# A change to a kernel

A Trainium2 kernel in raw Bass. Each change is traced through the code before it is run; then its result is given, and at the end why.

## The inputs

The reference program's inputs, by name, type and shape:

~~~text
x: float32 [32, 64, 128]
ctx_1024: float32 [32, 64, 128]
L0_xattn_Wq: float32 [128, 128]
L0_xattn_bq: float32 [128]
L0_xattn_Wk: float32 [128, 128]
L0_xattn_bk: float32 [128]
L0_xattn_Wv: float32 [128, 128]
L0_xattn_bv: float32 [128]
L0_xattn_Wo: float32 [128, 128]
L0_xattn_bo: float32 [128]
L0_ffn_w_gate: float32 [128, 8]
L0_ffn_w_g: float32 [8, 128, 176]
L0_ffn_w_u: float32 [8, 128, 176]
L0_ffn_w_d: float32 [8, 176, 128]
L1_xattn_Wq: float32 [128, 128]
L1_xattn_bq: float32 [128]
L1_xattn_Wk: float32 [128, 128]
L1_xattn_bk: float32 [128]
L1_xattn_Wv: float32 [128, 128]
L1_xattn_bv: float32 [128]
L1_xattn_Wo: float32 [128, 128]
L1_xattn_bo: float32 [128]
L1_ffn_gate_w: float32 [128, 8]
L1_ffn_W1: float32 [8, 128, 512]
L1_ffn_b1: float32 [8, 512]
L1_ffn_W2: float32 [8, 512, 128]
L1_ffn_b2: float32 [8, 128]
~~~

## The kernel

This version passes the check below. Parts that the changes do not touch are left out, as marked.

~~~python
from contextlib import ExitStack
import numpy as np
import concourse.bass as bass
from concourse import mybir
F32 = mybir.dt.float32
F16 = mybir.dt.float16
BF16 = mybir.dt.bfloat16
U32 = mybir.dt.uint32
ALU = mybir.AluOpType
ACT = mybir.ActivationFunctionType
AX = mybir.AxisListType
P = 128
# ... lines 13 to 17 left out
PAIRS = HEADS // 2
QUADS = 4
QUAD = HEADS // QUADS
HALF = HEADS * SEQ // 2
VW = HD + 1
EXPERTS = 8
M0 = 176
M1 = 512
HID0 = EXPERTS * M0
STEPS0 = HID0 // P
STEPS1 = M1 // P
G = 4
EPS = 1e-5
WSCALE = 1024.0
ASCALE = 16.0
HI_ROW, LO_ROW, HI2_ROW = 0, 32, 64
def positive_wait(eng, sem, value):
    if not isinstance(value, int) or value > 0:
        eng.wait_ge(sem, value)
def build(nc, a, out):
    tokens = a["x"].shape[0] * a["x"].shape[1]
    TILES = tokens // P
    GROUPS = TILES // G
    GT = G * P
    with ExitStack() as ctx:
# ... lines 43 to 47 left out
        mv = sb("mean_var", [P, TILES, 2], F32)
# ... lines 49 to 64 left out
        cols = sb("cols", [P, P], F32)
        N_B1 = EXPERTS * STEPS1
        bias16 = sb("bias16", [P, 6], F32)
        bv_cols = sb("bv_cols", [P, 2, 2, 64], F16)
# ... lines 69 to 74 left out
        identb = sb("identb", [P, P], BF16)
        minus_ones = sb("minus_ones", [P, HALF], BF16)
# ... lines 77 to 94 left out
        w_stage0 = [w12_flat[:, :].bitcast(F32)[:, n * HID0:(n + 1) * HID0] for n in range(3)]
# ... lines 96 to 109 left out
        pT = carve([2, 2, PAIRS, P], F16)
        p_f = carve([2, 4 * P], F32)
        mx = carve([2, HEADS], F32)
        m_cols = carve([2, P], BF16)
        m_T = carve([2, P], BF16)
# ... lines 115 to 117 left out
        ones_raw = p_f[:, 0, 0:HALF // 2].bitcast(F16)
# ... lines 119 to 138 left out
        comb16 = carve([TILES, P], F16)
        ps = ctx.enter_context(nc.psum_tensor("ps", [P, 8, 512], F32))
        half_bank = [ps[:, b, :].bitcast(F16) for b in range(8)]
# ... lines 142 to 148 stand in the diff
        A = sems("s_half s_ps mx mh ml mt_ps mt fold ex p_ps p_hi p_f p_lo p_lop o_ps rd on ot_ps ot_hi ot_lo y_ps res", "_a")
        F = [sems("xh xt_ps xt_hi xt_lo lg_ps lg top idx ex pr oh cb c16 ct_ps ct_a ct_d "
                  "up act hi lo down res " + ("t1 gt", "b1 b2_ps b2_r")[l], f"_f{l}") for l in range(2)]
        w_in = [a["L0_ffn_w_g"].rearrange("e d m -> d e m"), a["L0_ffn_w_u"].rearrange("e d m -> d e m"),
                a["L0_ffn_w_d"].rearrange("e m d -> (e m) d").rearrange("(j p) d -> p j d", p=P)]
        w_out = [wg, wu, wd]
# ... lines 155 to 160 stand in the diff
        W_NAMES = [f"L{l}_xattn_W{n}" for l in range(2) for n in "qkvo"]
        def alive(t):
            return not isinstance(t, int) or 0 <= t < TILES
        def value_parts(j, h2):
            rows = slice(64 * h2, 64 * h2 + 64)
# ... lines 166 to 170 left out
        def _(sp):
# ... lines 172 to 202 left out
            sp.wait_ge(s["zero"], 4)
            sp.wait_ge(s["ones"], 6)
            place_keys(0, 0)
            for c in range(3):
                sp.dma_start(w_stage0[c].rearrange("p (a b) -> p a b", b=w_in[c].shape[2]), w_in[c]).then_inc(s["ch0_in"], 16)
            sp.dma_start(iota8[:, :], a["iota8"]).then_inc(s["cst"], 16)
            sp.dma_start(expert_rows[:, :], a["expert_rows"]).then_inc(s["cst"], 16)
            def load_chunk(c):
                sp.dma_start(w_stage[:, c % 2, :].rearrange("p (a b) -> p a b", b=chunks[c].shape[2]),
                             chunks[c]).then_inc((s["ch_in0"], s["ch_in1"])[c % 2], 16)
            load_chunk(0)
# ... lines 214 to 220 stand in the diff
            for g in range(GROUPS):
                sp.wait_ge(F[1]["res"], (EXPERTS - 1) * GROUPS + g + 1)
                sp.dma_start(out_dram[:, G * g:G * (g + 1), :], x[:, G * g:G * (g + 1), :]).then_inc(s["out_d"], 16)
            sp.wait_ge(s["out_d"], 16 * GROUPS)
        @block.scalar
        def _(act):
            act.wait_ge(s["ones"], 1)
# ... lines 228 to 230 left out
            def weights_high(l):
                act.wait_ge(s["wt_ps"], l + 1)
                nc.scalar.activation(wq32[:, l, :], ps[:, 6 + l, 0:P], ACT.Copy, scale=ASCALE).then_inc(s["wt_hi"], 1)
                nc.scalar.activation(wT[:, 0, 4 * l + 1:4 * l + 4, :], ps[:, 6 + l, P:4 * P].rearrange("p (a b) -> p a b", a=3),
                                     ACT.Copy, scale=ASCALE).then_inc(s["wt_hi"], 1)
            def keys_high(l, g):
                n = GROUPS * l + g
                act.wait_ge(KV["k_ps"], n + 1)
                nc.scalar.activation(k_T[:, 0, g * GT:(g + 1) * GT], ps[:, 2 + g % 2, :], ACT.Identity,
                                     bias=bias16[:, 3 * l + 1:3 * l + 2]).then_inc(KV["k_hi"], 1)
            def values_high(l, j):
                act.wait_ge(KV["v_ps"], 2 * GROUPS * l + j + 1)
# ... lines 243 to 259 stand in the diff
                    T = TILES * l + t
                    if alive(t + 1):
                        act.wait_ge(q["p_ps"], 2 * T + 3)
# ... lines 263 to 290 stand in the diff
                    step(t)
            def routing_high(q, g):
                act.wait_ge(q["xt_ps"], g + 1)
                nc.scalar.activation(xTa[:, 0, g * GT:(g + 1) * GT], ps[:, xta_bank[g], :], ACT.Copy).then_inc(q["xt_hi"], 1)
            def routing(l):
                q = F[l]
# ... lines 297 to 303 left out
            def experts0():
                q = F[0]
                with act.Fori(0, GROUPS // 2) as i:
                    for k in range(2 * STEPS0 + 1):
                        n = 2 * STEPS0 * i + k
                        if k < 2 * STEPS0:
# ... lines 310 to 312 left out
                            nc.scalar.activation(act_f[:, k % 4, :], ps[:, k % 2, :], ACT.Silu,
                                                 scale=1 / WSCALE).then_inc(q["act"], 1)
# ... lines 315 to 325 left out
            def experts1():
                q = F[1]
                K = GROUPS * STEPS1
                def expert(e):
                    nc.scalar.activation(b1_now[:, :], b1_col[:, e, :], ACT.Copy).then_inc(q["b1"], 1)
                    act.wait_ge(q["b1"], e + 1)
                    for k in range(K):
# ... lines 333 to 335 left out
                        nc.scalar.activation(act_f[:, k % 4, :], ps[:, k % 4, :], ACT.Gelu,
                                             bias=b1_now[:, k % STEPS1:k % STEPS1 + 1], scale=1 / WSCALE).then_inc(q["act"], 1)
                        act.wait_ge(q["act"], n + 1)
                        positive_wait(act, q["down"], n - 3)
                        nc.scalar.activation(hid[:, k % 4, 0, :], act_f[:, k % 4, :], ACT.Copy).then_inc(q["hi"], 1)
# ... lines 341 to 343 left out
            weights_high(0)
            act.wait_ge(s["col_ps"], 1)
            nc.scalar.activation(cols[:, :], ps[:, 5, 0:P], ACT.Copy)
# ... lines 347 to 369 stand in the diff
        @block.gpsimd
        def _(pool):
            nc.gpsimd.memset(minus_half[:, :], -0.5).then_inc(s["zero"], 1)
            nc.gpsimd.memset(vals_flat[:, :].bitcast(F32), 0.0).then_inc(s["zero"], 1)
            nc.gpsimd.memset(bv_cols[:, :, :, :].rearrange("p l i c -> p (l i c)").bitcast(F32), 0.0).then_inc(s["zero"], 1)
            nc.gpsimd.memset(keys[:, 1, :, :].rearrange("p j k -> p (j k)").bitcast(F32), 0.0).then_inc(s["zero"], 1)
            nc.gpsimd.memset(comb16.rearrange("p t c -> p (t c)").bitcast(F32), 0.0).then_inc(s["zero"], 1)
            def rstds(t, width, n, slot=0):
                pool.wait_ge(s["agg"], n + width)
                nc.gpsimd.tensor_tensor(mv[:, bass.ds(t, width), :], mv_now[:, slot:slot + width, :],
                                        zero_eps[:, :].unsqueeze(1).broadcast_to([P, width, 2]), ALU.add).then_inc(s["ag"], width)
                pool.wait_ge(s["ag"], n + width)
                nc.gpsimd.tensor_tensor(rstd[:, bass.ds(t, width)], mv[:, bass.ds(t, width), 1:2].rearrange("p a o -> p (a o)"),
                                        minus_half[:, 0:1].broadcast_to([P, width]), ALU.pow).then_inc(s["rs"], width)
            def queries_normalise(l, g):
                positive_wait(pool, KV["xt_ps"], GROUPS * l + g - 1)
                pool.wait_ge(s["rs"], 2 * l * TILES + G * (g + 1))
                for t in range(G * g, G * g + G):
                    nc.gpsimd.tensor_scalar(fx[:, g % 2, (t % G) * P:(t % G + 1) * P], x[:, t, :], mv[:, t, 0:1], rstd[:, t:t + 1],
                                            ALU.subtract, ALU.mult).then_inc(KV["xh"], 1)
            def attention(l):
                q = A
                def step(t):
                    T = TILES * l + t
                    if alive(t + 1):
                        pool.wait_ge(q["p_f"], T + 2)
                        pool.wait_ge(q["p_hi"], 2 * T + 4)
# ... lines 397 to 405 stand in the diff
            for g in range(GROUPS):
                rstds(G * g, G, G * g)
                queries_normalise(0, g)
            attention(0)
            pool.wait_ge(s["rs"], 2 * TILES)
            q = F[0]
# ... lines 412 to 425 left out
        def _(dve):
            def carry_wait():
                nc.vector.tensor_copy(wait_carrier[:, 1:2], wait_carrier[:, 0:1])
            def spread(t, slot):
                nc.vector.bn_stats(stats[:, slot, :], x[:, t, :]).then_inc(s["st"], 1)
            def mean_var(slot):
                nc.vector.bn_aggr(mv_now[:, slot, :], stats[:, slot, :]).then_inc(s["agg"], 1)
# ... lines 433 to 442 left out
            def weights_low(l):
                dve.wait_ge(s["wt_hi"], 2 * l + 2)
                nc.vector.scalar_tensor_tensor(wT[:, 1, 4 * l + 1:4 * l + 4, :].rearrange("p a b -> p (a b)"), ps[:, 6 + l, P:4 * P], ASCALE,
                                               wT[:, 0, 4 * l + 1:4 * l + 4, :].rearrange("p a b -> p (a b)"),
                                               ALU.mult, ALU.subtract).then_inc(s["wt_lo"], 1)
            def value_bias_columns():
                for l in range(2):
                    nc.vector.tensor_copy(bv_cols[:, l, 0, 0:64:32], bias16[:, 3 * l + 2:3 * l + 3].broadcast_to([P, 2])).then_inc(s["bv"], 1)
                dve.wait_ge(s["bv"], 2)
                for l in range(2):
                    nc.vector.tensor_tensor(bv_cols[:, l, 1, 0:64:32], bias16[:, 3 * l + 2:3 * l + 3].broadcast_to([P, 2]), bv_cols[:, l, 0, 0:64:32],
                                            ALU.subtract).then_inc(s["bv"], 1)
            def output_bias():
                dve.wait_ge(s["bo_ps"], 1)
                for r in (0, 32):
                    nc.vector.scalar_tensor_tensor(bias_sum[r:r + 1, :, :], bias_raw[r:r + 1, :, :], ASCALE ** 2,
                                                   ps[r:r + 1, 0, 0:2 * P].rearrange("p (l d) -> p l d", l=2), ALU.mult, ALU.add).then_inc(s["bo"], 1)
                dve.wait_ge(s["bo"], 2)
                nc.vector.tensor_copy(bias_rows[0:1, :, :], bias_sum[0:1, :, :]).then_inc(s["bo"], 1)
                nc.vector.tensor_copy(bias_hi[32:33, :, :], bias_sum[32:33, :, :]).then_inc(s["bo"], 1)
                dve.wait_ge(s["bo"], 4)
                nc.vector.tensor_tensor(bias_rows[32:33, :, :], bias_sum[32:33, :, :], bias_hi[32:33, :, :], ALU.subtract).then_inc(s["bo"], 1)
            def group_statistics(g):
                dve.wait_ge((s["ld_x0"], s["ld_x1"], s["ld_x2"], s["ld_x3"])[g], 16)
                positive_wait(dve, s["agg"], G * g)
                for t in range(G):
                    spread(G * g + t, t)
                dve.wait_ge(s["st"], G * g + G)
                positive_wait(dve, s["ag"], G * g)
                for t in range(G):
                    mean_var(t)
            weights_low(0)
            dve.wait_ge(s["zero"], 2)
            for h2 in range(2):
                r = slice(64 * h2, 64 * h2 + 64)
                nc.vector.memset(vals[r, 0, :, :, :, h2, HD:VW].rearrange("p t b a o -> p (t b a) o"), 1.0).then_inc(s["ones"], 1)
# ... lines 479 to 485 stand in the diff
                nc.vector.tensor_scalar(b2_hi[r, :], b2_raw[r, :], WSCALE, None, ALU.mult).then_inc(s["small_hi"], 1)
                for l in range(2):
                    nc.vector.tensor_scalar(gate_w[:, l, 0, :], gate_raw[:, l, :], WSCALE, None, ALU.mult).then_inc(s["small_hi"], 1)
                dve.wait_ge(s["small_hi"], 5)
                nc.vector.scalar_tensor_tensor(b2_rows[r, :], b2_raw[r, :], WSCALE, b2_hi[r, :], ALU.mult, ALU.subtract).then_inc(s["small_lo"], 1)
                for l in range(2):
                    nc.vector.scalar_tensor_tensor(gate_w[:, l, 1, :], gate_raw[:, l, :], WSCALE, gate_w[:, l, 0, :],
                                                   ALU.mult, ALU.subtract).then_inc(s["small_lo"], 1)
            def keys_low(l, g):
                dve.wait_ge(KV["k_hi"], GROUPS * l + g + 1)
                r = slice(g * GT, (g + 1) * GT)
                nc.vector.scalar_tensor_tensor(k_T[:, 1, r], ps[:, 2 + g % 2, :], bias16[:, 3 * l + 1:3 * l + 2], k_T[:, 0, r],
                                               ALU.add, ALU.subtract).then_inc(KV["k_lo"], 1)
            def values_low(l, j):
                for h2 in range(2):
                    dve.wait_ge(KV["v_hi"], 4 * GROUPS * l + 2 * j + h2 + 1)
                    hi, lo, f = value_parts(j, h2)
                    nc.vector.tensor_tensor(lo, f, hi, ALU.subtract).then_inc(KV["v_lo"], 1)
            def queries_low(l, g):
                dve.wait_ge(KV["q_hi"], GROUPS * l + g + 1)
                r = slice(g * GT, (g + 1) * GT)
                nc.vector.scalar_tensor_tensor(q_T[:, 1, r], ps[:, 7, :], bias16[:, 3 * l:3 * l + 1], q_T[:, 0, r],
                                               ALU.add, ALU.subtract).then_inc(KV["q_lo"], 1)
            def attention(l):
# ... lines 510 to 515 stand in the diff
                    if alive(t - 1):
                        dve.wait_ge(q["o_ps"], T)
                        o = ps[:, 6, 0:PAIRS * PER_TILE * 2 * VW].rearrange("p (a b h v) -> p a b h v", b=2, h=2, v=VW)
                        nc.vector.reciprocal(rden[:, u, :].rearrange("p (a h) -> p a h", h=2), o[:, :, 0, :, HD]).then_inc(q["rd"], 1)
                        dve.wait_ge(q["rd"], T)
                        positive_wait(dve, q["ot_ps"], T - 2)
                        for b in range(PER_TILE):
                            rows = slice(64 * b, 64 * b + 64)
                            nc.vector.tensor_tensor(
                                o_n[rows, u, :].rearrange("p (a h v) -> p a h v", h=2, v=HD), o[rows, :, b, :, 0:HD],
                                rden[rows, u, :].rearrange("p (a h o) -> p a h o", h=2, o=1).broadcast_to([64, PAIRS, 2, HD]),
                                ALU.mult).then_inc(q["on"], 1)
                    if alive(t + 1):
                        dve.wait_ge(q["p_hi"], 2 * T + 3)
# ... lines 530 to 535 stand in the diff
                        nc.vector.tensor_tensor(oT[:, u, 1, :], ps[:, 7, 0:P], oT[:, u, 0, :], ALU.subtract).then_inc(q["ot_lo"], 1)
                    if alive(t + 3):
                        v = (t + 3) % 2
# ... lines 539 to 543 left out
                        positive_wait(dve, q["mt_ps"], T + 2)
                        m4 = mx[:, v, :].rearrange("p (n j) -> p n j", n=QUADS)
                        m_hi, m_lo = (m_cols[:, v, :].rearrange("p (n c j) -> p n c j", n=QUADS, j=QUAD)[:, :, c, :] for c in range(2))
                        nc.vector.tensor_copy(m_hi, m4).then_inc(q["mh"], 1)
                    if alive(t - 1):
                        dve.wait_ge(q["y_ps"], T)
                        nc.vector.scalar_tensor_tensor(x[:, t - 1, :], ps[:, 7, P:2 * P], inv, x[:, t - 1, :], ALU.mult, ALU.add).then_inc(q["res"], 1)
# ... lines 551 to 565 stand in the diff
                        low(F[l], LOW.index(t))
                    if t in NORMALISE:
# ... lines 568 to 576 stand in the diff
                normalise(l, GROUPS - 1)
                rank(q, GROUPS - 2)
                low(q, GROUPS - 1)
# ... lines 580 to 635 left out
            def experts0():
                q = F[0]
                nc.vector.memset(wait_carrier[:, :], 0.0).then_inc(q["res"], 1)
                with dve.Fori(0, GROUPS // 2) as i:
                    for k in range(2 * STEPS0):
                        n = 2 * STEPS0 * i + k
                        dve.wait_ge(q["act"], n + 1)
                        nc.vector.scalar_tensor_tensor(act_f[:, k % 4, :], ps[:, 2 + k % 2, :], 1 / WSCALE, act_f[:, k % 4, :],
                                                       ALU.mult, ALU.mult).then_inc(q["t1"], 1)
                        dve.wait_ge(q["t1"], n + 1)
                        if k >= 4:
                            dve.wait_ge(q["lo"], n - 3)
                        nc.vector.tensor_tensor(gated[:, k % 4, :], ps[:, 4 + k % 2, :], act_f[:, k % 4, :], ALU.mult).then_inc(q["gt"], 1)
# ... lines 649 to 655 stand in the diff
                        if k == STEPS0 + 4:
                            residual0(i, 0)
                    residual0(i, 1)
            def residual0(i, half):
                q = F[0]
                gi = 2 * i + half
                dve.wait_ge(q["down"], 2 * STEPS0 * i + STEPS0 * (half + 1))
                nc.vector.scalar_tensor_tensor(
                    x[:, bass.ds(8 * i + 4 * half, G), :].rearrange("p t d -> p (t d)"), ps[:, 6 + half, :], 1 / WSCALE,
                    x[:, bass.ds(8 * i + 4 * half, G), :].rearrange("p t d -> p (t d)"), ALU.mult, ALU.add).then_inc(q["res"], 1)
# ... lines 666 to 706 left out
            def accumulate(e, g, done):
                q = F[1]
                dve.wait_ge(q["down"], STEPS1 * done)
                for t in range(G):
# ... lines 711 to 732 stand in the diff
            for g in range(GROUPS):
# ... lines 734 to 740 stand in the diff
        @block.tensor
        def _(pe):
            def three(dst, lhs, rhs, start=True, stop=True, **kw):
                pe.matmul(dst, lhs[0], rhs[0], start=start, stop=False, **kw)
                pe.matmul(dst, lhs[0], rhs[1], start=False, stop=False, **kw)
                return pe.matmul(dst, lhs[1], rhs[0], start=False, stop=stop, **kw)
            pe.wait_ge(s["ids"], 16)
            def transpose_weights(l):
                pe.wait_ge((s["ld_w0"], s["ld_w1"])[l], 16 * 4)
                for n in range(4):
                    mm = pe.transpose(ps[:, 6 + l, n * P:(n + 1) * P], w_raw[:, 4 * l + n, :], ident[:, :])
                mm.then_inc(s["wt_ps"], 1)
            def W(l, which):
                n = 4 * l + "qkvo".index(which)
                return wT[:, 0, n, :], wT[:, 1, n, :]
            def transpose_context(g):
                pe.wait_ge((s["ld_c0"], s["ld_c1"], s["ld_c2"], s["ld_c3"])[g], 16)
                positive_wait(pe, s["ct_lo"], g - 1)
                for n in range(G):
                    mm = pe.transpose(ps[:, g % 2, n * P:(n + 1) * P], ctx_raw[:, G * g + n, :], ident[:, :])
                mm.then_inc(s["ct_ps"], 1)
            def project_keys(l, g):
# ... lines 763 to 765 left out
                r = slice(g * GT, (g + 1) * GT)
                three(ps[:, 2 + g % 2, :], W(l, "k"), (ctx_T[:, 0, r], ctx_T[:, 1, r])).then_inc(KV["k_ps"], 1)
            def project_values(l, j):
                wv = W(l, "v")
                positive_wait(pe, KV["v_lo"], 4 * GROUPS * l + 2 * j - 2)
                if l == 0 and j == 1:
                    pe.wait_ge(s["cols"], 1)
                for n in range(4):
                    c = [ctx_T[:, i, (4 * j + n) * SEQ:(4 * j + n + 1) * SEQ] for i in range(2)]
                    for ci, wi in ((0, 0), (0, 1), (1, 0)):
                        for h2 in range(2):
# ... lines 777 to 789 stand in the diff
            def output_bias():
                pe.wait_ge(s["wt_lo"], 2)
                pe.wait_ge(s["bv"], 4)
                for l in range(2):
                    mm = three(ps[0:64, 0, l * P:(l + 1) * P], (bv_cols[:, l, 0, :], bv_cols[:, l, 1, :]), W(l, "o"))
                mm.then_inc(s["bo_ps"], 1)
            def attention(l):
# ... lines 797 to 803 stand in the diff
                    if alive(t + 1):
                        for h in range(2):
                            pe.wait_ge(q["ex"], 2 * T + 3 + h)
                            positive_wait(pe, (q["p_lo"], q["p_f"])[h], T + 1)
                            for n in range(4):
# ... lines 809 to 814 stand in the diff
                            pe.wait_ge(KV["kd0"], 16 * QUADS * QUAD * (l + 1))
                        else:
                            pe.wait_ge(KV["kd1"], 16 * QUADS * QUAD * (l + 1))
                        positive_wait(pe, q["ex"], 2 * T + 4)
                        scores(t + 3, v, 0).then_inc(q["s_half"], 1)
                    if alive(t - 1):
                        pe.wait_ge(q["on"], 2 * T)
                        pe.wait_ge(q["mt"], min(T + 3, TILES * (l + 1)))
                        positive_wait(pe, q["res"], T - 1)
                        pe.transpose(ps[:, 7, 0:P], o_n[:, (t - 1) % 2, :], ident[:, :]).then_inc(q["ot_ps"], 1)
                    if alive(t + 2):
                        v = t % 2
                        pe.wait_ge(q["mt"], T + 3)
                        for h in range(2):
                            r = slice(64 * h, 64 * h + 64)
                            pe.matmul(ps[:, 2 * v + h, :], m_T[r, v, :], minus_ones[r, :], start=False, stop=True,
                                      skip_group_check=True).then_inc(q["fold"], 1)
                    if alive(t + 3):
                        pe.wait_ge(q["s_half"], T + 4)
# ... lines 834 to 839 stand in the diff
                    if alive(t):
                        pe.wait_ge(q["p_hi"], 2 * T + 2)
                        pe.wait_ge(q["p_lo"], T + 1)
                        pe.wait_ge(q["p_lop"], T + 1)
                        positive_wait(pe, q["on"], 2 * T)
                        for n in range(PAIRS):
                            w = PER_TILE * 2 * VW
# ... lines 847 to 857 stand in the diff
                        group_logits(l, LOGITS.index(t))
                def scores(t, v, odd):
                    for first, i in ((0, 0), (0, 1), (2, 0), (0, 2), (2, 1), (2, 2)):
                        n = first + odd
                        rows = slice(32 * n, 32 * n + 32)
                        qi, ki = ((0, 0), (0, 1), (1, 0))[i]
                        for b in range(PER_TILE):
                            tok = slice(P * t + SEQ * b, P * t + SEQ * b + SEQ)
                            mm = pe.matmul(ps[64 * b:64 * b + 64, 2 * v + n // 2, HALF // 2 * odd:HALF // 2 * (odd + 1)].rearrange("p (j k) -> p j k", j=QUAD),
# ... lines 867 to 870 left out
            def transpose_group(l, g):
# ... lines 872 to 876 left out
                for k in range(G):
                    pe.wait_ge(q["xh"], G * g + k + 1)
                    mm = pe.transpose(ps[:, xta_bank[g], k * P:(k + 1) * P], fx[:, g % 2, k * P:(k + 1) * P], ident[:, :])
                mm.then_inc(q["xt_ps"], 1)
            def group_logits(l, g):
# ... lines 882 to 890 left out
                for t in range(G * g, G * g + G):
                    r = slice(t * P, (t + 1) * P)
                    mm = three(ps[:, logit_bank[g % 2], t * EXPERTS:(t + 1) * EXPERTS], (xTa[:, 0, r], xTa[:, 1, r]),
                               (gate_w[:, l, 0, :], gate_w[:, l, 1, :]))
                mm.then_inc(q["lg_ps"], 1)
            def routing(l):
# ... lines 897 to 902 left out
                for t in range(TILES):
                    c = (t % 8) * P
                    mm = pe.transpose(half_bank[6 + t // 8][:, c:c + P], comb16[:, t, :], ident16[:, :])
                    if t % 8 == 7:
                        mm.then_inc(q["ct_ps"], 1)
            def down(dst, h, w, first, last):
                for t in range(G):
                    r = slice(t * P, (t + 1) * P)
                    mm = three(dst[:, r], (h[:, 0, r], h[:, 1, r]), w, start=first and t == 0, stop=last, skip_group_check=True)
# ... lines 912 to 918 stand in the diff
                    for k in range(K + LAG):
                        if k < K:
                            n = K * i + k
                            f = slice((k % STEPS0) * P, (k % STEPS0 + 1) * P)
# ... lines 923 to 926 left out
                            three(ps[:, k % 2, :], (wg[:, 0, f], wg[:, 1, f]), xs)
                            three(ps[:, 2 + k % 2, :], (wu[:, 0, f], wu[:, 1, f]), xs)
# ... lines 929 to 942 left out
            def up(e, k, n):
                q = F[1]
                g, f = divmod(k, STEPS1)
                fs = slice(f * P, (f + 1) * P)
                r = slice(g * GT, (g + 1) * GT)
                positive_wait(pe, q["act"], n - 3)
# ... lines 949 to 955 stand in the diff
                q = F[1]
                def output_biases(g):
                    if g >= 2:
                        pe.wait_ge(q["b2_r"], g - 1)
                    for t in range(G):
                        r = slice((G * g + t) * P, (G * g + t + 1) * P)
                        mm = pe.matmul(ps[:, 6 + g % 2, t * P:(t + 1) * P], combT[:, r], b2_rows[:, :], start=True, stop=True)
                    mm.then_inc(q["b2_ps"], 1)
                def expert(e, ahead):
                    for k in range(K1):
# ... lines 966 to 973 left out
                        if f == 0:
                            positive_wait(pe, q["res"], GROUPS * e + (g - 1))
# ... lines 976 to 979 left out
                with pe.Fori(1, EXPERTS - 1) as e:
                    expert(e, True)
                expert(EXPERTS - 1, False)
# ... lines 983 to 1008 stand in the diff
def constants():
    rows = np.zeros((P, HID0), np.float16)
    for r in (HI_ROW, LO_ROW):
        rows[r + np.arange(HID0) // M0, np.arange(HID0)] = 1
# ... lines 1013 to 1016 left out
    return {"minus_ones": minus, "ident": np.eye(P, dtype=np.float32), "expert_rows": rows, "two_rows": two,
# ... lines 1018 to 1031 left out
~~~

## The check

Each version is built for the chip and then run in the instruction-level simulator with its race detector on. The run must end, and the outputs must be finite and agree with the reference within bounds. A version can fail by a data race, a semaphore race, a deadlock, NaN or inf, wrong values, a read of memory that it has not written, or a refusal by the build. The simulator fills memory that was never written with NaN and refuses most reads of bytes that still belong to an earlier tile.

## Change 1, to the kernel above

~~~diff
--- before.py
+++ after.py
@@ -142,7 +142,7 @@
         m_bank = ps[:, 7, 2 * P:2 * P + P // 2].bitcast(BF16)
         xta_bank = (0, 1, 0, 1)
         logit_bank = (3, 4)
-        NORMALISE, TRANSPOSE, HIGH, LOW, LOGITS, RANK = (11, 12, 14), (13, 14, 15), (13, 14, 15), (13, 14, 15), (14, 15, 16), (15, 16)
+        NORMALISE, TRANSPOSE, HIGH, LOW, LOGITS, RANK = (11, 12, 15), (13, 14, 16), (13, 14, 16), (13, 14, 16), (14, 15, 16), (15, 16)
         s = sems("ld_x0 ld_x1 ld_x2 ld_x3 ld_c0 ld_c1 ld_c2 ld_c3 ld_w0 ld_w1 ld_k ld_s col_ps cols ids ones wt_ps wt_hi wt_lo ct_ps ct_hi ct_lo "
                  "small_hi small_lo zero st agg ag rs out_d ch0_in ch_in0 ch_in1 ch_hi ch_lo cst bv bo_ps bo")
         KV = sems("k_ps k_hi k_lo v_ps v_hi v_lo kd0 kd1 xh xt_ps xt q_ps q_hi q_lo", "_kv")
@@ -155,6 +155,8 @@
         chunks = [a["L1_ffn_W1"][e:e + 2].rearrange("e d f -> d e f") for e in range(0, EXPERTS, 2)]
         chunks += [a["L1_ffn_W2"][e:e + 2].rearrange("e (j p) d -> p (e j) d", p=P) for e in range(0, EXPERTS, 2)]
         CHUNK_STEPS = (2, 7, 12, 17)
+        PIECE_STEPS = (1, 3, 5, 7, 9, 11)
+        PIECES = len(PIECE_STEPS)
         x_dram = a["x"].rearrange("b s d -> (b s) d").rearrange("(t p) d -> p t d", p=P)
         c_dram = a["ctx_1024"].rearrange("b s d -> (b s) d").rearrange("(t p) d -> p t d", p=P)
         out_dram = out.rearrange("b s d -> (b s) d").rearrange("(t p) d -> p t d", p=P)
@@ -214,7 +216,7 @@
             load_chunk(1)
             place_keys(0, 1)
             for c in range(2, len(chunks)):
-                sp.wait_ge(s["ch_lo"], 3 + 2 * (c - 1))
+                sp.wait_ge(s["ch_lo"], PIECES + 2 * (c - 1))
                 load_chunk(c)
             place_keys(1, 0)
             place_keys(1, 1)
@@ -243,17 +245,20 @@
                 for h2 in range(2):
                     hi, lo, f = value_parts(j, h2)
                     nc.scalar.activation(hi, f, ACT.Copy).then_inc(KV["v_hi"], 1)
-            def queries_high(l, g):
+            def turned_queries(l, g):
                 n = GROUPS * l + g
                 act.wait_ge(KV["xt_ps"], n + 1)
                 positive_wait(act, KV["q_ps"], n - 1)
                 nc.scalar.activation(xT32[:, g % 2, :], ps[:, 6, :], ACT.Copy).then_inc(KV["xt"], 1)
+            def queries_high(l, g):
+                n = GROUPS * l + g
                 act.wait_ge(KV["q_ps"], n + 1)
                 nc.scalar.activation(q_T[:, 0, g * GT:(g + 1) * GT], ps[:, 7, :], ACT.Identity,
                                      bias=bias16[:, 3 * l:3 * l + 1]).then_inc(KV["q_hi"], 1)
-            def split_high(c):
+            def split_high(n):
+                c, r = n // 2, slice(n % 2 * HID0 // 2, (n % 2 + 1) * HID0 // 2)
                 act.wait_ge(s["ch0_in"], 16 * 3)
-                nc.scalar.activation(w_out[c][:, 0, :], w_stage0[c], ACT.Copy, scale=WSCALE).then_inc(s["ch_hi"], 1)
+                nc.scalar.activation(w_out[c][:, 0, r], w_stage0[c][:, r], ACT.Copy, scale=WSCALE).then_inc(s["ch_hi"], 1)
             def attention(l):
                 q = A
                 def step(t):
@@ -263,28 +268,29 @@
                         positive_wait(act, q["o_ps"], T)
                         nc.scalar.activation(pT[:, (t + 1) % 2, 0, 0:4, :], ps[:, 4, :].rearrange("p (a b) -> p a b", a=4),
                                              ACT.Copy).then_inc(q["p_hi"], 1)
+                    if alive(t + 1):
+                        act.wait_ge(q["p_ps"], 2 * T + 4)
+                        nc.scalar.activation(pT[:, (t + 1) % 2, 0, 4:8, :], ps[:, 5, :].rearrange("p (a b) -> p a b", a=4),
+                                             ACT.Copy).then_inc(q["p_hi"], 1)
+                    if alive(t + 2):
+                        act.wait_ge(q["mt_ps"], T + 3)
+                        positive_wait(act, q["fold"], 2 * T + 2)
+                        nc.scalar.activation(m_T[:, t % 2, :], m_bank, ACT.Copy).then_inc(q["mt"], 1)
                     if alive(t - 1):
                         act.wait_ge(q["ot_ps"], T)
                         positive_wait(act, q["y_ps"], T - 2)
                         nc.scalar.activation(oT[:, (t - 1) % 2, 0, :], ps[:, 7, 0:P], ACT.Copy).then_inc(q["ot_hi"], 1)
-                    if alive(t + 1):
-                        act.wait_ge(q["p_ps"], 2 * T + 4)
-                        nc.scalar.activation(pT[:, (t + 1) % 2, 0, 4:8, :], ps[:, 5, :].rearrange("p (a b) -> p a b", a=4),
-                                             ACT.Copy).then_inc(q["p_hi"], 1)
-                        positive_wait(act, q["p_lop"], T)
-                        nc.scalar.activation(p_f[:, (t + 1) % 2, :], ps[:, 5, :], ACT.Copy).then_inc(q["p_f"], 1)
                     if alive(t + 2):
                         for h in range(2):
                             act.wait_ge(q["fold"], 2 * T + 5 + h)
                             positive_wait(act, q["p_ps"], 2 * T + 1 + h)
                             nc.scalar.activation(probs[:, t % 2, h * HALF:(h + 1) * HALF], ps[:, 2 * (t % 2) + h, :], ACT.Exp,
                                                  scale=float(HD) ** -0.5 / ASCALE ** 2).then_inc(q["ex"], 1)
-                    if alive(t + 3):
-                        act.wait_ge(q["mt_ps"], T + 4)
-                        positive_wait(act, q["fold"], 2 * T + 4)
-                        nc.scalar.activation(m_T[:, (t + 3) % 2, :], m_bank, ACT.Copy).then_inc(q["mt"], 1)
-                    if l == 0 and t in (3, 7, 11):
-                        split_high((3, 7, 11).index(t))
+                    if alive(t + 1):
+                        positive_wait(act, q["p_lop"], T)
+                        nc.scalar.activation(p_f[:, (t + 1) % 2, :], ps[:, 5, :], ACT.Copy).then_inc(q["p_f"], 1)
+                    if l == 0 and t in PIECE_STEPS:
+                        split_high(PIECE_STEPS.index(t))
                     if t in HIGH:
                         routing_high(F[l], HIGH.index(t))
                 for t in range(-3, TILES + 1):
@@ -347,23 +353,34 @@
             nc.scalar.activation(bias16[:, :], ps[:, 5, N_B1:N_B1 + 6], ACT.Copy, scale=ASCALE).then_inc(s["cols"], 1)
             act.wait_ge(s["cols"], 1)
             act.wait_ge(s["zero"], 3)
-            for g in range(GROUPS):
+            def context_high(g):
                 act.wait_ge(s["ct_ps"], g + 1)
                 nc.scalar.activation(ctx_T[:, 0, g * GT:(g + 1) * GT], ps[:, g % 2, :], ACT.Copy).then_inc(s["ct_hi"], 1)
+            context_high(0)
+            context_high(1)
+            for g in range(GROUPS):
                 keys_high(0, g)
                 values_high(0, 2 * g)
                 values_high(0, 2 * g + 1)
+                turned_queries(0, g)
+                if g + 2 < GROUPS:
+                    context_high(g + 2)
+                if g == 1:
+                    weights_high(1)
                 queries_high(0, g)
-            weights_high(1)
             attention(0)
             routing(0)
             experts0()
-            act.wait_ge(F[0]["res"], GROUPS + 1)
             for g in range(GROUPS):
                 keys_high(1, g)
                 values_high(1, 2 * g)
                 values_high(1, 2 * g + 1)
-                queries_high(1, g)
+                if g == 0:
+                    act.wait_ge(F[0]["res"], GROUPS + 1)
+                turned_queries(1, g)
+                if g > 0:
+                    queries_high(1, g - 1)
+            queries_high(1, GROUPS - 1)
             attention(1)
             routing(1)
             experts1()
@@ -397,9 +414,9 @@
                         positive_wait(pool, q["o_ps"], T)
                         nc.gpsimd.tensor_tensor(pT[:, (t + 1) % 2, 1, 4:8, :].rearrange("p a b -> p (a b)"), p_f[:, (t + 1) % 2, :],
                                                 pT[:, (t + 1) % 2, 0, 4:8, :].rearrange("p a b -> p (a b)"), ALU.subtract).then_inc(q["p_lop"], 1)
-                    if alive(t - 1):
-                        rstds(t - 1, 1, t + ((2 * l + 1) * TILES - 1), (t - 1) % 2)
-                for t in range(-3, TILES + 1):
+                    if alive(t - 2):
+                        rstds(t - 2, 1, t + ((2 * l + 1) * TILES - 2), t % 2)
+                for t in range(-3, TILES + 2):
                     step(t)
             pool.wait_ge(s["zero"], 4)
             pool.wait_ge(s["ones"], 2)
@@ -479,7 +496,6 @@
             nc.vector.tensor_copy(ident16[:, :], ident[:, :])
             nc.vector.tensor_copy(identb[:, :], ident[:, :]).then_inc(s["ones"], 1)
             def small_operands():
-                dve.wait_ge(s["ld_s"], 16 * (1 + 4 + 2 + 3 + 1))
                 for r in (HI_ROW, LO_ROW):
                     nc.vector.tensor_scalar(b2_rows[r:r + EXPERTS, :], b2_raw[r:r + EXPERTS, :], WSCALE, None, ALU.mult).then_inc(s["small_hi"], 1)
                 r = slice(HI2_ROW, HI2_ROW + EXPERTS)
@@ -510,6 +526,13 @@
                 q = A
                 inv = 1 / ASCALE ** 2
                 hh = HEADS // 2
+                def statistics(t):
+                    dve.wait_ge(q["res"], TILES * l + t + 1)
+                    positive_wait(dve, s["agg"], t + ((2 * l + 1) * TILES - 1))
+                    spread(t, t % 2)
+                    dve.wait_ge(s["st"], t + (2 * l + 1) * TILES + 1)
+                    positive_wait(dve, s["ag"], t + ((2 * l + 1) * TILES - 1))
+                    mean_var(t % 2)
                 def step(t):
                     T = TILES * l + t
                     u = (t - 1) % 2
@@ -530,6 +553,8 @@
                         positive_wait(dve, q["o_ps"], T)
                         nc.vector.tensor_tensor(pT[:, (t + 1) % 2, 1, 0:4, :].rearrange("p a b -> p (a b)"), ps[:, 4, :],
                                                 pT[:, (t + 1) % 2, 0, 0:4, :].rearrange("p a b -> p (a b)"), ALU.subtract).then_inc(q["p_lo"], 1)
+                    if alive(t - 2):
+                        statistics(t - 2)
                     if alive(t - 1):
                         dve.wait_ge(q["ot_hi"], T)
                         positive_wait(dve, q["y_ps"], T - 2)
@@ -551,15 +576,12 @@
                     if alive(t + 3):
                         dve.wait_ge(q["mh"], T + 4)
                         nc.vector.tensor_tensor(m_lo, m4, m_hi, ALU.subtract).then_inc(q["ml"], 1)
-                    if alive(t - 1):
-                        dve.wait_ge(q["res"], T)
-                        positive_wait(dve, s["agg"], t + ((2 * l + 1) * TILES - 2))
-                        spread(t - 1, u)
-                        dve.wait_ge(s["st"], t + (2 * l + 1) * TILES)
-                        positive_wait(dve, s["ag"], t + ((2 * l + 1) * TILES - 2))
-                        mean_var(u)
-                    if l == 0 and t in (3, 7, 11):
-                        chunk0_low((3, 7, 11).index(t))
+                    if l == 0 and t in PIECE_STEPS:
+                        chunk0_low(PIECE_STEPS.index(t))
+                    if l == 0 and t == -1:
+                        output_bias()
+                    if l == 0 and t == 0:
+                        small_operands()
                     if t in RANK:
                         rank(F[l], RANK.index(t))
                     if t in LOW:
@@ -568,9 +590,11 @@
                         normalise(l, NORMALISE.index(t))
                 for t in range(-3, TILES + 1):
                     step(t)
-            def chunk0_low(c):
-                dve.wait_ge(s["ch_hi"], c + 1)
-                nc.vector.scalar_tensor_tensor(w_out[c][:, 1, :], w_stage0[c], WSCALE, w_out[c][:, 0, :],
+                statistics(TILES - 1)
+            def chunk0_low(n):
+                c, r = n // 2, slice(n % 2 * HID0 // 2, (n % 2 + 1) * HID0 // 2)
+                dve.wait_ge(s["ch_hi"], n + 1)
+                nc.vector.scalar_tensor_tensor(w_out[c][:, 1, r], w_stage0[c][:, r], WSCALE, w_out[c][:, 0, r],
                                                ALU.mult, ALU.subtract).then_inc(s["ch_lo"], 1)
             def routing(l):
                 q = F[l]
@@ -649,7 +673,7 @@
                         for h in range(2):
                             if k - h in CHUNK_STEPS:
                                 m = CHUNK_STEPS.index(k - h)
-                                dve.wait_ge(s["ch_hi"], 4 * i + (3 + m + 1))
+                                dve.wait_ge(s["ch_hi"], 4 * i + (PIECES + m + 1))
                                 r = slice(h * M1, (h + 1) * M1)
                                 nc.vector.scalar_tensor_tensor(w12[:, 1, 4 * i + m, r], w_stage[:, m % 2, r], WSCALE,
                                                                w12[:, 0, 4 * i + m, r], ALU.mult, ALU.subtract).then_inc(s["ch_lo"], 1)
@@ -711,22 +735,29 @@
                     ins = nc.vector.scalar_tensor_tensor(x[:, G * g + t, :], ps[:, 4 + g % 2, t * P:(t + 1) * P],
                                                          comb[:, G * g + t, bass.ds(e, 1)], x[:, G * g + t, :], ALU.mult, ALU.add)
                 ins.then_inc(q["res"], 1)
-            for g in range(GROUPS):
-                group_statistics(g)
+            def context_low(g):
                 dve.wait_ge(s["ct_hi"], g + 1)
                 r = slice(g * GT, (g + 1) * GT)
                 nc.vector.tensor_tensor(ctx_T[:, 1, r], ps[:, g % 2, :], ctx_T[:, 0, r], ALU.subtract).then_inc(s["ct_lo"], 1)
-                if g == 0:
-                    dve.wait_ge(s["cols"], 1)
-                    value_bias_columns()
+            context_low(0)
+            group_statistics(0)
+            context_low(1)
+            dve.wait_ge(s["cols"], 1)
+            for g in range(GROUPS):
                 keys_low(0, g)
                 values_low(0, 2 * g)
                 values_low(0, 2 * g + 1)
+                if g + 1 < GROUPS:
+                    group_statistics(g + 1)
+                if g + 2 < GROUPS:
+                    context_low(g + 2)
+                if g == 0:
+                    value_bias_columns()
+                if g == 1:
+                    weights_low(1)
+                    dve.wait_ge(s["ld_s"], 16 * (1 + 4 + 2 + 3 + 1))
+                    nc.vector.tensor_copy(minus_ones[:, :], ones_raw).then_inc(s["ones"], 1)
                 queries_low(0, g)
-            weights_low(1)
-            small_operands()
-            nc.vector.tensor_copy(minus_ones[:, :], ones_raw).then_inc(s["ones"], 1)
-            output_bias()
             attention(0)
             routing(0)
             experts0()
@@ -734,7 +765,9 @@
                 keys_low(1, g)
                 values_low(1, 2 * g)
                 values_low(1, 2 * g + 1)
-                queries_low(1, g)
+                if g > 0:
+                    queries_low(1, g - 1)
+            queries_low(1, GROUPS - 1)
             attention(1)
             routing(1)
             experts1()
@@ -777,13 +810,15 @@
                             mm = pe.matmul(ps[64 * h2:64 * h2 + 64, 4 + j % 2, n * P:(n + 1) * P], c[ci], wv[wi],
                                            start=(ci + wi == 0), stop=(ci == 1))
                 mm.then_inc(KV["v_ps"], 1)
-            def project_queries(l, g):
+            def turn_queries(l, g):
                 n = GROUPS * l + g
                 pe.wait_ge(KV["xh"], TILES * l + G * g + G)
                 positive_wait(pe, KV["xt"], n)
                 for k in range(G):
                     mm = pe.transpose(ps[:, 6, k * P:(k + 1) * P], fx[:, g % 2, k * P:(k + 1) * P], ident[:, :])
                 mm.then_inc(KV["xt_ps"], 1)
+            def project_queries(l, g):
+                n = GROUPS * l + g
                 pe.wait_ge(KV["xt"], n + 1)
                 positive_wait(pe, KV["q_lo"], n)
                 pe.matmul(ps[:, 7, :], wq32[:, l, :], xT32[:, g % 2, :], start=True, stop=True).then_inc(KV["q_ps"], 1)
@@ -797,7 +832,6 @@
                 q = A
                 if l == 0:
                     pe.wait_ge(s["ones"], 10)
-                    pe.wait_ge(s["bo"], 5)
                 pe.wait_ge(KV["q_lo"], GROUPS * (l + 1))
                 def step(t):
                     T = TILES * l + t
@@ -809,6 +843,11 @@
                                 c = (4 * h + n) * P
                                 mm = pe.transpose(ps[:, 4 + h, n * P:(n + 1) * P], probs[:, (t + 1) % 2, c:c + P], ident[:, :])
                             mm.then_inc(q["p_ps"], 1)
+                    if alive(t + 2):
+                        pe.wait_ge(q["ml"], T + 3)
+                        positive_wait(pe, q["mt"], T + 2)
+                        positive_wait(pe, q["res"], min(T - 1, TILES * (l + 1)))
+                        pe.transpose(m_bank, m_cols[:, t % 2, :], identb[:, :]).then_inc(q["mt_ps"], 1)
                     if alive(t + 3):
                         v = (t + 3) % 2
                         if t + 3 < G:
@@ -834,6 +873,7 @@
                         scores(t + 3, (t + 3) % 2, 1).then_inc(q["s_ps"], 1)
                     if alive(t - 1):
                         pe.wait_ge(q["ot_lo"], T)
+                        pe.wait_ge(s["bo"], 5)
                         dst = ps[:, 7, P:2 * P]
                         three(dst, (oT[:, (t - 1) % 2, 0, :], oT[:, (t - 1) % 2, 1, :]), W(l, "o"), stop=False)
                         pe.matmul(dst, two_rows[:, :], bias_rows[:, l, :], start=False, stop=True).then_inc(q["y_ps"], 1)
@@ -847,11 +887,6 @@
                             mm = three(ps[:, 6, n * w:(n + 1) * w].rearrange("p (b v) -> p b v", b=PER_TILE), (pT[:, t % 2, 0, n, :], pT[:, t % 2, 1, n, :]),
                                        [vals[:, i, t, :, n, :, :].rearrange("p b h v -> p b (h v)") for i in range(2)])
                         mm.then_inc(q["o_ps"], 1)
-                    if alive(t + 3):
-                        pe.wait_ge(q["ml"], T + 4)
-                        positive_wait(pe, q["mt"], T + 3)
-                        positive_wait(pe, q["res"], T)
-                        pe.transpose(m_bank, m_cols[:, (t + 3) % 2, :], identb[:, :]).then_inc(q["mt_ps"], 1)
                     if t in TRANSPOSE:
                         transpose_group(l, TRANSPOSE.index(t))
                     if t in LOGITS:
@@ -912,7 +947,7 @@
                 return mm
             def experts0():
                 q = F[0]
-                pe.wait_ge(s["ch_lo"], 3)
+                pe.wait_ge(s["ch_lo"], PIECES)
                 K = 2 * STEPS0
                 LAG = 3
                 with pe.Fori(0, GROUPS // 2) as i:
@@ -949,7 +984,7 @@
                 three(ps[:, k % 4, :], (w1[:, 0, e, fs], w1[:, 1, e, fs]),
                       (xTa[:, 0, r], xTa[:, 1, r])).then_inc(q["up"], 1)
             def expert1_start():
-                pe.wait_ge(s["ch_lo"], 3 + 2 * len(chunks))
+                pe.wait_ge(s["ch_lo"], PIECES + 2 * len(chunks))
                 for k in range(LAG1):
                     up(0, k, k)
             def experts1():
@@ -983,26 +1018,35 @@
             transpose_weights(0)
             pe.wait_ge(s["ld_k"], 16 * 7)
             pe.transpose(ps[:, 5, 0:P], col_raw[:, :], ident[:, :]).then_inc(s["col_ps"], 1)
+            transpose_context(0)
+            transpose_context(1)
             for g in range(GROUPS):
-                transpose_context(g)
                 project_keys(0, g)
                 project_values(0, 2 * g)
                 project_values(0, 2 * g + 1)
-                if g == 0:
-                    pe.wait_ge(s["wt_lo"], 1)
+                turn_queries(0, g)
+                if g + 2 < GROUPS:
+                    transpose_context(g + 2)
+                if g == 1:
+                    pe.wait_ge(KV["q_lo"], g)
+                    transpose_weights(1)
+                    pe.wait_ge(s["wt_lo"], 2)
+                if g == 3:
+                    output_bias()
                 project_queries(0, g)
-            pe.wait_ge(KV["q_lo"], GROUPS)
-            transpose_weights(1)
-            output_bias()
             attention(0)
             routing(0)
             experts0()
-            pe.wait_ge(F[0]["res"], GROUPS + 1)
             for g in range(GROUPS):
                 project_keys(1, g)
                 project_values(1, 2 * g)
                 project_values(1, 2 * g + 1)
-                project_queries(1, g)
+                if g == 0:
+                    pe.wait_ge(F[0]["res"], GROUPS + 1)
+                turn_queries(1, g)
+                if g > 0:
+                    project_queries(1, g - 1)
+            project_queries(1, GROUPS - 1)
             attention(1)
             routing(1)
             experts1()
~~~

### Trace

1. The hunks in order.
 - Schedule tuples: groups 2 of NORMALISE/TRANSPOSE/HIGH/LOW move later.
 - PIECE_STEPS: chunk 0 is split in six halves of 704 columns; the `ch_hi`/`ch_lo` constants go from 3 to PIECES.
 - ACT: `queries_high` is split in two; in `attention` the `m_T` copy is for tile t+2 and comes before `ot_hi`, and `p_f` comes last. The prologue is reordered, with `weights_high(1)` at g=1.
 - Pool: `rstds` runs on tile t-2, with one more step.
 - DVE: `statistics(t-2)`; `output_bias()` moves into step -1 and `small_operands()` into step 0; `minus_ones` and `weights_low(1)` move to g=1.
 - PE: `turn_queries` is split off, the m transpose moves to tile t+2, `wait_ge(s["bo"], 5)` moves from the attention start to the y block, `output_bias()` moves to g=3, and `transpose_weights(1)` moves to g=1.

2. Chunk pieces. n=0 gives c=0 and columns 0:704; n=1 gives 704:1408; n=5 gives c=2 and 704:1408. `chunk0_low(n)` waits `ch_hi >= n+1`. SP for c=2 waits 6+2=8, which is six pieces plus both halves of chunk 0 of the next set; for c=7 it waits 18. The counts agree. w12 overlies `w_stage0`, and PE waits `ch_lo >= 6` before the first expert matmul. Whether the ACT split also waits is on left-out lines.

3. Statistics. For tile τ the Pool count is n = τ+(2l+1)·16, as before, and its slot t%2 equals τ%2. With l=0, τ=0: agg >= 15, st >= 17, ag >= 15. With τ=15: agg >= 30, which means tile 13 is finished, and that tile last used slot 1. Tile 15 is spread after the DVE loop, and Pool reads it at step 17. The `res` wait for τ=t-2 is met by DVE step t-1. This closes.

4. Does the moved m transpose collide in bank 7? At step t PE waits `mt >= T+2`, so the former m was copied, and `res >= T-1`, so the y of tile t-2 was read. ACT's copy waits `mt_ps >= T+3` and `fold >= 2T+2`, which frees slot t%2. The ot transpose waits `mt >= T+3`, so ACT has finished with bank 7 before PE writes there again. At t=-2 (l=0) `ml >= 1` comes from DVE step -3. At t=13 `mt` reaches 16. No cycle appears, since each wait looks to a prior step or to an earlier block of the same step.

5. The ACT order p_hi, p_hi, mt, ot_hi, ex, p_f. PE step t+1 needs `p_f >= T+2` before bank 5 is rewritten, and ACT gives it at the end of step t. Pool's `p_lop` at step t needs that same value. PE uses it only at step t+1. There is no deadlock.

6. Later FFN steps. Normalise 2 at step 15 needs rs of tile 11, which Pool makes at step 13. Transpose 2, high 2, low 2 and logits 2 follow each other at step 16. Bank 0 was last exponentiated for tile 14 at step 12. Closed as far as the printed lines go.

7. Bank 7 in the prologue. At g=1 PE waits `q_lo >= 1`, writes the layer-1 weights to bank 7, then waits `wt_lo >= 2` before `project_queries(0, 1)`. ACT's `weights_high(1)` and DVE's `weights_low(1)` both precede their queries call at g=1. The dropped `wt_lo >= 1`: `wq32` is covered for PE because DVE waited `wt_hi >= 2` in `weights_low(0)` before anything PE later waits on. The lines of `project_keys` that wait are left out.

8. Who uses bank 0 around `output_bias`? PE at g=3 writes `ps[0:64, 0, l * P:(l + 1) * P]`, bank 0, columns 0:256, and increments `bo_ps`. DVE reads `ps[r:r + 1, 0, 0:2 * P]` at r=0 and r=32. Before the change, PE waited `bo >= 5` at the start of attention, so the read was over before any score was written. Now that wait stands under `alive(t - 1)`, first reached at t=1.

9. What does PE write before t=1? At t=-3, v=0: `scores(0, 0, 0)` has n=0 and writes `ps[64 * b:64 * b + 64, 0, 0:256]`, that is bank 0, all partitions, the very columns of the bias product. Its waits are `ones >= 10`, `q_lo >= 4`, `kd0`, and `ex` at 2·(-3)+4 = -2, which is none. None depends on `output_bias` on DVE. `ones` reaches its count by the `minus_ones` copy at g=1, long before.

10. Could DVE read it early? Its call stands at `if l == 0 and t == -1`, after the blocks of steps -3 and -2 and after `p_lo` of step -1, which waits `p_hi >= 2·(-1)+3 = 1`. That needs `p_ps`, then `ex` of tile 0, then its scores in bank 0. So the bias product is already gone when DVE reads: `bias_sum` would take score data on every schedule.

11. Is the read at least ordered against PE's next write of bank 0? `ml` of tile 2 reaches 3 in DVE step -1, just before `output_bias()`. PE at t=0 waits `ml >= 3`, transposes m, waits `mt >= 3`, and issues the fold of tile 2: `pe.matmul(ps[:, 2 * v + h, :], ...)` with v=0, h=0, bank 0, partitions 0 and 32 included. Nothing in that chain waits on `bo`. So the DVE read of bank 0 and the PE fold into bank 0 are unordered. ACT's exp of tile 2 reads bank 0 in the same window, also unordered against DVE. The Trainium skill's PSUM page says two different engines on one bank and quadrant at once raise a collision, and that reads against reads count too.

12. `small_operands` at step 0 and the `bias_raw` read at step -1: whether those raw buffers share space with attention buffers is on left-out lines. `ones_raw` lies in `p_f`, whose first write, at step -1, comes after PE's `ones >= 10`, so that one closes.

13. Weighing. The counts for statistics, pieces, the m transpose and the weights hold. The fault is bank 0: the `bo` wait moved past the score writes while the DVE read moved later. It has two faces. The bias is overwritten on all schedules, and the DVE read has no order against the fold of tile 2 and the exp. The race detector should meet the unordered access during the run, before outputs are compared, so a data race is forecast ahead of wrong values.

Verdict before the run: it fails with a data race (chance of passing: 4 in 100).

### Result

The version failed with a data race.

~~~text
PsumBankConflict: PSUM bank conflict (core 0): PE WRITE(ps) and the earlier DVE READ(ps) both use PSUM bank 0, partitions 0-31, and nothing orders them: the earlier instruction is DVE instruction #94 and engine PE is only synchronized with DVE instructions through #93.
Prior Instruction I-2039 : DVE TensorScalarPtr wait:S[bo_ps]>=1 out=[dt.float32@bias_sum_set:[[256, 1], [1, 256]]] in=[dt.float32@bias_raw_set:[[256, 1], [1, 256]], 256, dt.float32@ps_set:[[4096, 1], [1, 256]]] op0=AluOpType.mult reverse0=False op1=AluOpType.add reverse1=False apply_transpose=False is_tensor_scalar_addr=False is_scalar_tensor_tensor=True is_tensor_tensor_scan=False negate_second_output=False  update:S[bo]++1
Current Instruction I-4372 :  PE Matmult wait:S[mt_a]>=3 out=[dt.float32@ps_set:[[4096, 128], [1, 512]]] in=[dt.bfloat16@minus_ones_set:[[512, 64], [1, 512]], dt.bfloat16@area_set+10560:[[24800, 64], [1, 128]]] start_tensor_calc=False stop_tensor_calc=True tile_size=(64, 128) tile_position=(0, 0)  update:S[fold_a]++1
~~~

## Trying a fix

Step 11 found this fault. I-2039, DVE #94, is the r=0 read in `output_bias`, `bo_ps` >= 1; I-4372 is the fold after `mt_a` >= 3, bank 0, partitions 0-31. Sharing a quadrant, the product needs a bank unused until that read, and a `bo` wait.

~~~diff
--- before.py
+++ after.py
@@ -474,5 +474,5 @@
                 for r in (0, 32):
                     nc.vector.scalar_tensor_tensor(bias_sum[r:r + 1, :, :], bias_raw[r:r + 1, :, :], ASCALE ** 2,
-                                                   ps[r:r + 1, 0, 0:2 * P].rearrange("p (l d) -> p l d", l=2), ALU.mult, ALU.add).then_inc(s["bo"], 1)
+                                                   ps[r:r + 1, 6, 0:2 * P].rearrange("p (l d) -> p l d", l=2), ALU.mult, ALU.add).then_inc(s["bo"], 1)
                 dve.wait_ge(s["bo"], 2)
                 nc.vector.tensor_copy(bias_rows[0:1, :, :], bias_sum[0:1, :, :]).then_inc(s["bo"], 1)
@@ -826,6 +826,7 @@
                 pe.wait_ge(s["wt_lo"], 2)
                 pe.wait_ge(s["bv"], 4)
+                pe.wait_ge(KV["xt"], GROUPS)
                 for l in range(2):
-                    mm = three(ps[0:64, 0, l * P:(l + 1) * P], (bv_cols[:, l, 0, :], bv_cols[:, l, 1, :]), W(l, "o"))
+                    mm = three(ps[0:64, 6, l * P:(l + 1) * P], (bv_cols[:, l, 0, :], bv_cols[:, l, 1, :]), W(l, "o"))
                 mm.then_inc(s["bo_ps"], 1)
             def attention(l):
@@ -874,9 +875,9 @@
                     if alive(t - 1):
                         pe.wait_ge(q["ot_lo"], T)
-                        pe.wait_ge(s["bo"], 5)
                         dst = ps[:, 7, P:2 * P]
                         three(dst, (oT[:, (t - 1) % 2, 0, :], oT[:, (t - 1) % 2, 1, :]), W(l, "o"), stop=False)
                         pe.matmul(dst, two_rows[:, :], bias_rows[:, l, :], start=False, stop=True).then_inc(q["y_ps"], 1)
                     if alive(t):
+                        pe.wait_ge(s["bo"], 5)
                         pe.wait_ge(q["p_hi"], 2 * T + 2)
                         pe.wait_ge(q["p_lo"], T + 1)
~~~

The product enters bank 6 after ACT's fourth `xt` copy and stays until DVE reads it at step -1. PE waits `bo` >= 5 before the first output product at step 0, which also covers `bias_rows` for y at step 1. DVE needs nothing later from PE, so no cycle appears. The remaining risk is a hidden fault in the layer-1 prologue or the moved routing steps, where buffer overlays and several waits are on left-out lines. Chance of passing: 66 in 100.

The patched version passed the check.

The pass confirms that the bias product in bank 6 is read before attention writes there; the patched version was not run on a chip. The patch cures the fault. `KV["xt"]` repeats the wait that `project_queries(0, 3)` makes next. What it gives up is slack: the output product of step 0 now waits for `bo`, not only y at step 1. Another bank is not the only way: reading bank 0 on DVE at g=3, with a wait on `bo` before the scores, should also order the accesses, but that was not run.

## Why change 1 failed

The deciding rule is that two engines that use one PSUM bank and quadrant must be ordered, whichever columns they touch. Here the fold even writes the columns that DVE reads. Before the change, `pe.wait_ge(s["bo"], 5)` at the start of `attention` kept PE's scores and folds out of bank 0 until the bias product had been read.

A chip would be harmed: by the code, tile 0's scores overwrite the product before DVE reads it (wrong values, though the failed run stopped before outputs were compared), and the Trainium skill's PSUM page makes a simultaneous access a hardware error.

The trace in hindsight. The forecast was right, and steps 8 to 11 decided it. Step 10's second face, the product overwritten by tile 0's scores, follows from the code, but the run stopped before its effect on the outputs was compared; the patched version does not have it, since bank 6 takes no scores. The unordered exp of tile 2 in step 11 also follows from the code; the run stopped at the fold that must come before it. Steps 2, 6, 7 and 12 rest partly on left-out lines. The patched version leaves the statistics, the piece counts, the m transpose and the prologue order as the change made them, so its pass settles those doubts for the simulator only.

To carry over. When a wait is moved later because its result is first used there, check what else it guarded: between the old place and the new one, list every write to a buffer that its producer still has to read and, in PSUM, every access by another engine to the same bank and quadrant. Each needs some other order.
